# A change to a kernel

A Trainium2 kernel in raw Bass. Each change is traced through the code before it is run; then its result is given, and at the end why.

## The inputs

The reference program's inputs, by name, type and shape:

~~~text
L0_attn_x: float32 [16, 256, 128]
L0_attn_W_theta: float32 [32, 128]
L0_attn_W_phi: float32 [32, 128]
L0_attn_W_g: float32 [128, 128]
L0_ffn_w1_w: float32 [512, 128]
L0_ffn_w1_s: float32 [512]
L0_ffn_w2_w: float32 [512, 128]
L0_ffn_w2_s: float32 [512]
L0_ffn_h1_w: float32 [512, 512]
L0_ffn_h1_s: float32 [512]
L0_ffn_h2_w: float32 [512, 512]
L0_ffn_h2_s: float32 [512]
L0_ffn_w3_w: float32 [128, 512]
L0_ffn_w3_s: float32 [128]
L1_attn_W_Q: float32 [128, 128]
L1_attn_W_K: float32 [128, 128]
L1_attn_W_V: float32 [128, 128]
L1_attn_W_O: float32 [128, 128]
L1_ffn_Wr: float32 [8, 128]
L1_ffn_A: float32 [8, 64, 128]
L1_ffn_Bw: float32 [8, 128, 64]
~~~

## The kernel

This version passes the check below. Parts that the changes do not touch are left out, as marked.

~~~python
from contextlib import ExitStack
from dataclasses import dataclass, field
import numpy as np
import concourse.bass as bass
from concourse import mybir
F32 = mybir.dt.float32
F32R = mybir.dt.float32r
BF16 = mybir.dt.bfloat16
ALU = mybir.AluOpType
ACT = mybir.ActivationFunctionType
AX = mybir.AxisListType.X
NB = 16
S = 256
D = 128
HID = 512
NC = 8
TC = 512
NH = 16
DHEAD = 8
EPS = 1e-5
NEG = -1.0e30
SCALE = float(1.0 / np.sqrt(np.float32(DHEAD)))
PARTS = [(0, 1024), (1024, 3072), (3072, 5632)]
@dataclass
class Step:
    name: str
    n: int
    c: int = 0
    j: int = 0
    h: int = 0
    u: int = 0
    g: int = 0
    s: int = 0
    kind: str = ""
    b: int = 0
    b2: int = 0
    i: int = 0
    x: int = 0
    emptied: list = field(default_factory=list)
    emptied2: list = field(default_factory=list)
    given: object = None
    src: object = None
    at: dict = field(default_factory=dict)
    done: float = 0.0
TAKES = {
    "weights": [("V", 2.0, 2.1)], "scan": [("A", 1.9, 2.0)], "second_parts": [("V", 0.6, 0.6)],
    "flag": [("P", 0.1, 0.2), ("V", 0.1, 0.15)], "mark": [("P", 0.1, 0.1)],
    "stat": [("V", 1.39, 1.48)], "power": [("G", 1.02, 1.03)], "scaled": [("V", 0.07, 0.15)],
    "norm": [("V", 0.51, 0.6), ("G", 1.54, 1.57)], "norm_a": [("A", 1.54, 1.65)],
    "xtf": [("P", 0.36, 0.6), ("A", 0.48, 0.59), ("V", 0.6, 0.69)], "xta": [("P", 0.36, 0.6), ("A", 0.48, 0.59)],
    "xtp": [("P", 0.36, 0.6), ("A", 0.48, 0.59)],
    "up": [("P", 0.92, 1.07)], "silu": [("A", 0.57, 0.68)], "mul": [("V", 0.66, 0.75)],
    "split": [("A", 0.49, 0.6), ("V", 0.6, 0.69)], "hid": [("P", 0.92, 1.07)], "gelu": [("A", 0.69, 0.66)],
    "down": [("P", 0.92, 1.07)], "y": [("A", 0.57, 0.67)], "back": [("P", 0.37, 0.6), ("V", 0.6, 0.68)],
    "theta": [("P", 0.98, 1.05), ("A", 0.48, 0.57)], "phi": [("P", 0.44, 0.71), ("A", 0.32, 0.43)],
    "pg": [("P", 0.99, 1.06), ("A", 0.26, 0.36)], "att0": [("P", 1.08, 1.15), ("V", 0.6, 0.68)],
    "table": [("P", 1.1, 1.3), ("V", 0.6, 0.68)], "logit": [("P", 0.37, 0.55), ("V", 0.85, 0.95)],
    "tanh": [("A", 0.09, 0.2)], "gate": [("V", 0.14, 0.23)], "pick": [("G", 2.75, 2.82)], "pick_b": [("G", 1.25, 1.3)],
    "expert": [("P", 0.42, 0.6), ("V", 0.33, 0.41)],
    "qk": [("P", 0.95, 1.02), ("V", 1.9, 2.05)], "turned": [("G", 1.23, 1.27)],
    "cast0": [("A", 0.52, 0.62), ("S", 0.95, 0.95), ("D", 2.5)], "rest0": [("G", 1.11, 1.16)],
    "cast1": [("A", 0.52, 0.62), ("S", 0.95, 0.95), ("D", 2.5)],
    "rest1": [("G", 1.12, 1.16), ("S", 0.95, 0.95), ("D", 2.3)], "reloc": [("S", 2.95, 2.95), ("D", 3.6)],
    "value": [("P", 0.83, 1.05), ("A", 0.48, 0.59)], "vexp": [("A", 0.31, 0.41)], "ones": [("G", 2.64, 2.7)],
    "pass1": [("P", 0.35, 0.51), ("V", 0.868, 0.95)], "peak": [("V", 0.88, 1.0)],
    "max_out": [("P", 0.22, 0.29), ("V", 0.2, 0.27), ("S", 1.18, 1.18), ("D", 3.2)],
    "pass2": [("P", 0.18, 0.34), ("A", 0.69, 0.81), ("G", 0.59, 0.63)],
    "weigh": [("P", 0.79, 0.86), ("A", 0.27, 0.38)], "ot_out": [("S", 0.45, 0.45), ("D", 6.6)],
    "vl_in": [("S", 1.12, 1.12), ("D", 3.7)], "recip": [("V", 1.66, 1.74)], "norm_out": [("G", 0.68, 0.72)],
    "proj": [("P", 0.64, 0.71), ("V", 0.33, 0.41)], "store": [("S", 0.9, 0.9)], "sel": [("S", 0.5, 0.5)],
    "spread": [("P", 3.6, 3.8), ("V", 2.15, 2.3)],
}
HOPS = {"P": 0.06, "V": 0.04, "A": 0.04, "G": 0.08, "S": 0.05}
BESIDE = ("norm",)
KINDS = {"up": "r", "hid": "r", "down": "r", "pass1": "h", "pass2": "h"}
TABLES = {"silu": "silu", "gelu": "gelu", "pass2": "exp"}
AHEAD = 0.0
KEPT = 4
QUEUED = 1.5
LEAD = 14
QUEUE = [(0, 0), (0, 1), (0, 2)] + [(p, c - 3 * p) for c in range(3, NC) for p in (0, 1)] + [(1, 5), (1, 6), (1, 7)]
class Ring:
    def __init__(self, ids):
        self.ids, self.i = list(ids), -1
        self.free = {k: [] for k in self.ids}
    def get(self, order):
        while True:
            for k in range(len(self.ids)):
                i = self.ids[(self.i + 1 + k) % len(self.ids)]
                free = self.free[i]
                if free is not None and order.left(free) <= order.clock["P"] + AHEAD:
                    self.i = self.ids.index(i)
                    self.free[i] = None
                    return i, free
            yield
class Order:
    def __init__(self):
        self.steps, self.count = [], {}
        self.clock = dict.fromkeys("PVAGS", 0.0)
        self.lnr = Ring(range(3))
        self.xtr = Ring(range(2))
        self.sr = Ring((6, 7))
        self.gr = Ring(range(3))
        self.l0r = Ring(range(1))
        self.moer = Ring(range(2))
        self.xpr = Ring(range(2))
        self.rope = Ring(range(1))
        self.yr = Ring(range(1))
        self.bank = [[] for _ in range(6)]
        self.jobs = []
        self.l0_done = set()
        self.queue = list(QUEUE)
        self.ups = 0
        self.last_down = {}
        self.dead = []
        self.first = None
        self.turn = {"prep": 0, "reloc": 0, "peaks": 0, "probs": 0}
        self.qfree = [None] * KEPT
        self.vfree = [None] * KEPT
        self.otfree = [[], []]
        self.vcfree = [[], []]
        self.hmfree = []
        self.pbfree = [[], [], [], []]
        self.outs = [0] * NC
        self.table = self.pe = ""
        self.lay()
    def put(self, name, **k):
        n = self.count.get(name, 0)
        self.count[name] = n + 1
        st = Step(name, n, **k)
        self.steps.append(st)
        src = list(st.src) if isinstance(st.src, (list, tuple)) else [st.src]
        if name in ("hid", "down"):
            src = src[st.x:st.x + 2]
        ready = max([s.at["A"] if s.name in ("cast0", "cast1") else s.done for s in src if s is not None]
                    + [self.left(st.emptied)])
        later = self.left(st.emptied2)
        t = ready
        for i, (eng, us, *way) in enumerate(TAKES[name]):
            if eng == "D":
                t += us
                continue
            if eng == "P":
                kind = KINDS.get(name, "f")
                self.clock["P"] += 0.08 * (kind != "h" and self.pe == "h")
                self.pe = kind
            if eng == "A":
                table = "gelu" if name == "tanh" and self.table == "silu" else TABLES.get(name, self.table)
                self.clock["A"] += 1.29 * (table != self.table)
                self.table = table
            if i or name == "up":
                t = max(t, later - 0.45 * (name == "up"))
            s0 = max((ready if name in BESIDE else t) + HOPS[eng], self.clock[eng])
            self.note(eng, s0, s0 + us, name)
            self.clock[eng] = s0 + us
            t = st.at[eng] = s0 + way[0]
        st.done = max([t] + [st.at[e] for e in st.at if name in BESIDE])
        return st
    def note(self, eng, a, z, name):
        pass
    def left(self, steps):
        return max([s.at["A"] if s.name == "pass2" else s.at["V"] - 0.25 if s.name == "logit" else s.done
                    for s in steps or []] + [0.0])
    def add(self, prio, job):
        self.jobs.append((prio, len(self.steps), job))
    def run(self):
        while self.jobs:
            n = len(self.steps)
            self.jobs.sort(key=lambda j: (j[0]() if callable(j[0]) else j[0], j[1]))
            for j in list(self.jobs):
                if next(j[2], "end") == "end":
                    self.jobs.remove(j)
                if len(self.steps) > n:
                    break
            else:
                self.clock["P"] += 0.1
                assert self.clock["P"] < 1e4, "no job can go on"
    def until(self, t):
        while self.clock["P"] + AHEAD < t:
            yield
    def single(self):
        while True:
            ok = [b for b in range(6) if self.bank[b] is not None and self.left(self.bank[b]) <= self.clock["P"] + AHEAD]
            if ok:
                b = min(ok, key=lambda b: self.left(self.bank[b]))
                free, self.bank[b] = self.bank[b], None
                return b, free
            yield
    def pair(self, eng):
        while True:
            for b in (4, 2, 0):
                if self.clock[eng] < self.clock["P"] + QUEUED and self.bank[b] is not None and self.bank[b + 1] is not None and self.left(self.bank[b] + self.bank[b + 1]) <= self.clock["P"] + AHEAD:
                    return b
            yield
    def layer_norm(self, kind, c, src):
        i, free = yield from self.lnr.get(self)
        st = self.put("stat", kind=kind, c=c, i=i, emptied=free, src=src)
        yield from self.until(st.done - 0.5)
        st = self.put("power", kind=kind, c=c, i=i, src=st)
        yield from self.until(st.done - 0.3)
        if kind == "n":
            st = self.put("scaled", c=c, i=i, src=st)
        nm = self.put("norm_a" if kind == "n" else "norm", kind=kind, c=c, i=i, src=st)
        yield from self.until(nm.done)
        return i, nm
    def feed(self, s, box):
        p, c = box["ffn"]
        while p and c not in self.l0_done:
            yield
        i, nm = yield from self.layer_norm("f", c, None)
        b, free = yield from self.sr.get(self)
        xt = self.put("xtf", c=c, s=s, i=i, b=b, emptied=free, src=nm)
        self.lnr.free[i] = [xt]
        self.sr.free[b] = [xt]
        box["xt"] = xt
    def next_feed(self, s):
        if not self.queue:
            return None
        box = {"ffn": self.queue.pop(0)}
        self.add(1, self.feed(s, box))
        return box
    def stream(self, s):
        box = self.next_feed(s)
        while box:
            p, c = box["ffn"]
            first = (p, c) == QUEUE[0]
            while "xt" not in box:
                yield
            xt = box["xt"]
            yield from self.until(xt.done)
            parts, last = [], None
            for j in range(4):
                b, free = yield from self.single()
                b2, free2 = yield from self.single()
                g, gfree = yield from self.gr.get(self)
                mm = self.put("up", c=c, j=j, s=s, b=b, b2=b2, emptied=free, emptied2=free2, src=xt)
                si = self.put("silu", c=c, j=j, b=b, i=g, emptied=gfree, src=mm)
                h = self.put("mul", c=c, j=j, b=b2, i=g, src=si)
                self.bank[b], self.bank[b2] = [si], [h]
                if last is not None:
                    parts.append(self.put("split", c=c, j=j - 1, s=s, g=0, i=last.i, src=last))
                    self.gr.free[last.i] = [parts[-1]]
                last = h
                if first and j < 2:
                    self.put("weights", j=1 + j)
                if first and j > 1:
                    self.put("scan", j=j - 2)
            parts.append(self.put("split", c=c, j=3, s=s, g=0, i=h.i, src=h))
            self.gr.free[h.i] = [parts[-1]]
            box = self.next_feed(s)
            for lay in range(2):
                nxt = []
                for j in range(4):
                    b, free = yield from self.single()
                    for x in (0, 2):
                        yield from self.until(parts[x + 1].done)
                        mm = self.put("hid", c=c, j=j, x=x, g=lay, s=s, b=b, emptied=free, src=parts)
                        if not x:
                            yield
                    ge = self.put("gelu", c=c, j=j, g=lay, b=b, src=mm)
# ... lines 261 to 266 left out
                if first and lay == 0:
                    self.put("second_parts")
                    b, free = yield from self.sr.get(self)
                    self.sr.free[b] = [self.put("flag", b=b, emptied=free)]
                    self.put("mark")
                    for x in range(2):
                        b, free = yield from self.sr.get(self)
                        self.sr.free[b] = [self.put("table", x=x, b=b, emptied=free)]
            b, free = yield from self.single()
            for x in (0, 2):
                yield from self.until(parts[x + 1].done)
                mm = self.put("down", c=c, s=s, x=x, b=b, emptied=free, src=parts)
                if not x:
                    yield
            self.last_down[s] = mm
# ... lines 282 to 286 left out
    def ending(self, p, c, b, mm):
        _, free = yield from self.yr.get(self)
        y = self.put("y", c=c, b=b, src=mm, emptied=free)
        self.bank[b] = [y]
        yield from self.until(y.done)
        b, free = yield from self.sr.get(self)
        bk = self.put("back", c=c, b=b, emptied=free, src=y)
        self.sr.free[b] = [bk]
        self.yr.free[0] = [bk]
        self.add(2, self.first_moe(c, bk) if p else self.attn0(c, bk))
    def normed_T(self, kind, c, src):
        yield from self.until(src.done - 0.5)
        i, nm = yield from self.layer_norm(kind, c, src)
        x, xfree = yield from self.xtr.get(self)
        b, free = yield from self.sr.get(self)
        xt = self.put("xta", c=c, i=i, x=x, b=b, emptied=free, emptied2=xfree, src=nm)
        self.lnr.free[i] = [xt]
        self.sr.free[b] = [xt]
        yield from self.until(xt.done)
        return x, xt
    def attn0(self, c, src):
        sr = self.sr
        x, xt = yield from self.normed_T("a", c, src)
        q, qfree = yield from self.l0r.get(self)
        b, free = yield from sr.get(self)
        th = self.put("theta", c=c, x=x, b=b, emptied=free, emptied2=qfree, src=xt)
        sr.free[b] = [th]
# ... lines 314 to 317 left out
        self.xtr.free[x] = [ph]
        yield from self.until(ph.done)
        b, free = yield from sr.get(self)
        mm = self.put("pg", c=c, b=b, emptied=free, emptied2=qfree, src=ph)
        sr.free[b] = [mm]
        yield from self.until(mm.done)
        b, free = yield from sr.get(self)
        o = self.put("att0", c=c, b=b, emptied=free, src=(mm, th))
        self.l0r.free[q] = [o]
        sr.free[b] = [o]
        yield from self.until(o.done)
        self.l0_done.add(c)
    def moe(self, c, src, kind):
        x, xt = yield from self.normed_T(kind, c, src)
        n, nfree = yield from self.moer.get(self)
        b, free = yield from self.sr.get(self)
        lg = self.put("logit", c=c, x=x, i=n, b=b, emptied=free, emptied2=nfree, src=xt)
        self.sr.free[b] = [lg]
# ... lines 336 to 341 left out
        out = []
        for h, p in enumerate((wb, wb2)):
            yield from self.until(p.done)
            b, free = yield from self.sr.get(self)
# ... lines 346 to 348 left out
        self.xtr.free[x] = self.moer.free[n] = out
        return o
    def first_moe(self, c, src):
        o = yield from self.moe(c, src, "m")
        yield from self.prepare(c, o)
    def prepare(self, c, src):
        sr = self.sr
# ... lines 356 to 360 left out
        b, free = yield from sr.get(self)
        xt = self.put("xtp", c=c, i=i, x=x, b=b, emptied=free, emptied2=xfree, src=nm)
        self.lnr.free[i] = [xt]
        sr.free[b] = [xt]
# ... lines 365 to 367 left out
        for side in (1, 0):
            if a is not None:
                yield from self.until(a.at["G"] - 1.0)
            b, free = yield from sr.get(self)
# ... lines 372 to 380 left out
        self.rope.free[0] = []
        b, free = yield from sr.get(self)
        va = self.put("value", c=c, x=x, b=b, emptied=free)
        sr.free[b] = [va]
        self.xpr.free[x] = [va]
        for h in range(2):
            self.add(6, self.attend(2 * c + h, a, va))
    def opening(self):
        for n in range(KEPT):
            m = 1 if n < 3 else 2
            while len(self.dead) < m:
                yield
            yield from self.until(self.dead[m - 1].done)
            self.qfree[n] = self.vfree[n] = [self.put("ones", i=n, x=m, src=self.dead[m - 1])]
        self.put("sel")
    def attend(self, u, prep, va):
        while self.turn["reloc"] != u or self.qfree[u % KEPT] is None:
            yield
        yield from self.until(max(self.left(self.qfree[u % KEPT]), prep.done - 0.5))
        rl = self.put("reloc", u=u, c=u // 2, emptied=self.qfree[u % KEPT], src=prep)
        self.qfree[u % KEPT] = None
        self.turn["reloc"] += 1
        self.add(self.lead, self.peaks(u, rl))
        while self.vfree[u % KEPT] is None:
            yield
        yield from self.until(self.left(self.vfree[u % KEPT]))
        self.put("vexp", u=u, src=va, emptied=self.vfree[u % KEPT])
        self.vfree[u % KEPT] = None
    def lead(self):
        return 5.5 if self.count.get("pass1", 0) < self.count.get("pass2", 0) + LEAD else 6.5
    def peaks(self, u, rl):
        while self.turn["peaks"] != u:
            yield
        yield from self.until(rl.done)
        for i in range(8):
            k = yield from self.pair("V")
            p1 = self.put("pass1", u=u, g=i, src=rl, b=k, emptied=self.bank[k] + self.bank[k + 1])
            self.bank[k] = self.bank[k + 1] = [p1]
            yield
        self.turn["peaks"] += 1
        self.add(3.5, self.maxima(u, p1))
    def maxima(self, u, p1):
        yield from self.until(p1.done - 0.3)
        pk = self.put("peak", u=u, src=p1, emptied=self.hmfree)
        yield from self.until(pk.done)
        b, free = yield from self.sr.get(self)
        mx = self.put("max_out", u=u, b=b, emptied=free, src=pk)
        self.hmfree = [mx]
        self.sr.free[b] = [mx]
        yield from self.until(mx.done)
        self.add(6, self.probs(u, mx))
    def probs(self, u, mx):
        while self.turn["probs"] != u or len(self.dead) < 2:
            yield
        ps = []
# ... lines 436 to 456 left out
    def weigh(self, u, g):
        b, free = yield from self.sr.get(self)
        w = self.put("weigh", u=u, g=g, b=b, emptied=free, emptied2=self.otfree[u % 2])
        self.sr.free[b] = [w]
        self.pbfree[2 * g % 4] = self.pbfree[2 * g % 4 + 1] = [w]
        self.last_weigh = w
# ... lines 463 to 481 left out
        b, free = yield from self.sr.get(self)
        o = self.put("proj", c=u // 2, u=u, b=b, emptied=free, src=on)
        self.vcfree[u % 2] = [o]
        self.sr.free[b] = [o]
# ... lines 486 to 490 left out
    def lay(self):
        self.put("weights", j=0)
        self.add(3, self.stream(0))
        self.add(3, self.stream(1))
        self.add(4, self.opening())
        self.run()
class Once:
    def __init__(self, e, seen=None):
        self.e, self.seen = e, dict(seen or {})
    def wait_ge(self, sem, n):
        if n > 0 and self.seen.get(id(sem), 0) < n:
            self.e.wait_ge(sem, n)
            self.seen[id(sem)] = n
def build(nc, I, out):
    order = Order()
    with ExitStack() as ctx:
        def sb(name, shape, dt=F32):
            return ctx.enter_context(nc.sbuf_tensor(name, shape, dt))
        def sem(name):
            return ctx.enter_context(nc.semaphore(name))
        X = sb("X", [128, 32, D])
        IDN = sb("IDN", [128, 128])
        IDB = sb("IDB", [128, 128], BF16)
        IM = sb("IM", [128, 2, 128], BF16)
        MK = sb("MK", [128, 2, 2, 128], BF16)
        SC = sb("SC", [128, 17])
        TH = sb("TH", [128, 32])
        PG = sb("PG", [128, 160])
        WR = sb("WR", [128, 8])
        WQ = sb("WQ", [128, 3, 128])
        WO = sb("WO", [128, 128])
        COS = sb("COS", [128, S])
        SIN = sb("SIN", [128, S])
        MHALF = sb("MHALF", [128, 4])
        ST = sb("ST", [128, 3, 4, 6])
        MV = sb("MV", [128, 3, 4, 2])
        VE = sb("VE", [128, 3, 4])
        RS = sb("RS", [128, 3, 4])
        NR = sb("NR", [128, 3, 4])
        XN = sb("XN", [128, 3, 4, 128])
        XT = sb("XT", [128, 2, TC])
        TOP = sb("TOP", [128, 2, 2, 8])
        WHO = sb("WHO", [128, 2, 2, 8], mybir.dt.uint32)
        BOTH = sb("BOTH", [1, 2, 2, 2], mybir.dt.uint32)
        DF = sb("DF", [128, 2, 2])
        TT = sb("TT", [128, 2, 2])
        GS = sb("GS", [128, 2, 2, 2])
        PT = sb("PT", [128, 8, 128])
        WT = sb("WT", [128, 2, 128])
        WB = sb("WB", [128, 2, 2, 128])
        FL = sb("FL", [128, 3])
        FS = sb("FS", [128, 4])
        FI = sb("FI", [1, 1], mybir.dt.int32)
        Y = sb("Y", [128, TC])
        THT = sb("THT", [32, TC])
        PH = sb("PH", [128, 4, 160])
        MM = sb("MM", [32, 2, 128])
        XP = sb("XP", [128, 2, TC])
        AE = XT[:, 0, :].rearrange("p (k d) -> p k d", k=4)
        BT = XT[:, 1, :].rearrange("p (k d) -> p k d", k=4)
        MASKS = XP[:, 0, :].rearrange("p (k d) -> p k d", k=4)
        RA = sb("RA", [128, 2, TC])
        MX = sb("MX", [128, 2, 3, NH])
        HM = sb("HM", [128, 2, 2, NH], BF16)
        MT = sb("MT", [32, 2, S], BF16)
        def staged(stack, name, shape, dt=F32):
            return stack.enter_context(nc.sbuf_tensor(name, shape, dt))
# ... lines 558 to 560 left out
        VS = sb("VS", [128, 32, 128])
        CB = sb("CB", [128, 2, 3, TC], BF16)
        first = ExitStack()
        XH, XL, PH_, PL_ = {}, {}, {}, {}
# ... lines 565 to 570 left out
        G = staged(first, "G", [128, 3, TC])
        WH = staged(first, "WH", [128, 5632], F32R)
        WL = staged(first, "WL", [128, 5632], F32R)
        first.close()
        QS, KS, VA = {}, {}, {}
# ... lines 576 to 579 left out
        PB = sb("PB", [128, 4, 3, 2, 128])
        OT = [sb(f"OT{n}", [128, 4, S]) for n in range(2)]
        VC = sb("VC", [128, 2, S])
        LC = sb("LC", [128, 2, S])
        SEL = sb("SEL", [128, 8, 128])
        PSA = ctx.enter_context(nc.psum_tensor("PSA", [128, 8, 512], F32))
        DQ = nc.dram_tensor("dq", [NB, 6, 2, 8, 8, S], BF16)
        DKK = nc.dram_tensor("dk", [NB, 6, 2, 8, 8, S], BF16)
        DO = nc.dram_tensor("do", [NB, 4, 32, 4, S], F32)
# ... lines 589 to 611 left out
        v_turn, v_mx, v_peak, v_mt, v_rc = (sem(n) for n in ("v_turn", "v_mx", "v_peak", "v_mt", "v_rc"))
        g_c, g_rs, g_xn, g_ones, g_wb, g_turn, g_rest, g_sel, g_on = (
            sem(n) for n in ("g_c", "g_rs", "g_xn", "g_ones", "g_wb", "g_turn", "g_rest", "g_sel", "g_on"))
        xin = I["x"].rearrange("b (c p) d -> p (b c) d", p=128)
        xout = out.rearrange("b (c p) d -> p (b c) d", p=128)
        n_w4 = 10 * 16
        n_dk = 6 * 16
        def bank(i):
            return PSA[:, i, :]
        def chunk(c):
            return X[:, 4 * c:4 * c + 4, :].rearrange("p a d -> p (a d)")
        def cut(t, k):
            return t[:, TC * k:TC * k + TC]
        nth_down, k = {}, 0
        for st in order.steps:
            if st.name == "down" and st.x:
                k += 1
                nth_down[id(st)] = k
        x_age, ages, nth_x, k = {}, {}, {}, 0
        for st in order.steps:
            ages[id(st)] = x_age.get(st.c, 0)
            if st.name in ("back", "att0", "expert", "proj"):
                k += 1
                x_age[st.c] = nth_x[id(st)] = k
        def emptied(w, steps):
            for st in steps:
                m = st.n + 1
                if st.name == "xtf":
                    w.wait_ge(v_xl, m)
                elif st.name == "xta":
                    w.wait_ge(a_xt, m)
                elif st.name == "xtp":
                    w.wait_ge(a_xp, m)
                elif st.name == "silu":
                    w.wait_ge(a_silu, m)
                elif st.name == "mul":
                    w.wait_ge(v_h, m)
                elif st.name == "split":
                    w.wait_ge(v_lo, m)
                elif st.name == "y":
                    w.wait_ge(a_y, m)
                elif st.name in ("back", "att0", "expert", "proj"):
                    w.wait_ge(v_x, nth_x[id(st)])
                elif st.name == "flag":
                    w.wait_ge(v_flag, m)
                elif st.name == "theta":
                    w.wait_ge(a_theta, m)
                elif st.name == "phi":
                    w.wait_ge(a_phi, m)
                elif st.name == "pg":
                    w.wait_ge(a_pg, m)
                elif st.name == "logit":
                    w.wait_ge(v_who, 2 * m)
                elif st.name == "table":
                    w.wait_ge(v_table, m)
                elif st.name == "qk":
                    w.wait_ge(v_turn, 3 * m - 1)
                elif st.name == "value":
                    w.wait_ge(a_value, m)
                elif st.name == "max_out":
                    w.wait_ge(v_mt, m)
                elif st.name == "pass1":
                    w.wait_ge(v_mx, m)
                elif st.name == "pass2":
                    w.wait_ge(a_prob, m)
                elif st.name == "weigh":
                    w.wait_ge(a_ot, m)
                elif st.name == "spread":
                    w.wait_ge(v_on, 2)
                else:
                    assert False, st.name
        def wh_done(w, part):
            if part == 0:
                w.wait_ge(v_wh, 1)
            else:
                w.wait_ge(a_wh, part)
        def ffns_dead(w, n):
            for st in order.dead[:n]:
                w.wait_ge(p_down, nth_down[id(st)])
        def tensor(e, w, steps, lo):
            def term(o, col, hi, low, part, first, last):
                e.matmul(o, WH[:, col:col + 128], hi, start=first, stop=False)
                if lo:
                    w.wait_ge(v_wl, part + 1)
                    e.matmul(o, WL[:, col:col + 128], hi, start=False, stop=False)
                return e.matmul(o, WH[:, col:col + 128], low, start=False, stop=last)
            for st in steps:
                n, c, b, u, g = st.n, st.c, st.b, st.u, st.g
# ... lines 700 to 710 left out
                elif st.name == "up":
# ... lines 712 to 714 left out
                    emptied(w, st.emptied)
                    term(bank(b), 128 * j, XH[st.s][:, :], XL[st.s][:, :], 0, True, True).then_inc(p_up, 1)
                    emptied(w, st.emptied2)
                    term(bank(st.b2), 512 + 128 * j, XH[st.s][:, :], XL[st.s][:, :], 0, True, True).then_inc(p_up, 1)
                elif st.name == "hid":
                    H, L = PH_[st.s, "ab"[g]], PL_[st.s, "ab"[g]]
# ... lines 721 to 728 left out
                elif st.name == "down":
                    H, L = PH_[st.s, "a"], PL_[st.s, "a"]
# ... lines 731 to 733 left out
                        t = term(bank(b), 5120 + 128 * k, cut(H, k), cut(L, k), 2, k == 0, k == 3)
                    if st.x:
                        t.then_inc(p_down, 1)
                elif st.name == "back":
                    w.wait_ge(a_y, st.src.n + 1)
                    emptied(w, st.emptied)
                    for j in range(4):
                        t = e.transpose(PSA[:, b, 128 * j:128 * j + 128], Y[:, 128 * j:128 * j + 128], IDN[:, :])
                    t.then_inc(p_back, 1)
                elif st.name == "flag":
                    w.wait_ge(v_sec, 2)
                    w.wait_ge(g_c, 1)
                    emptied(w, st.emptied)
                    e.matmul(PSA[0:1, b, 0:1], FL[:, 0:1], FS[:, 3:4], start=True, stop=True).then_inc(p_flag, 1)
                elif st.name == "theta":
                    w.wait_ge(a_xt, st.src.n + 1)
                    w.wait_ge(s_w[4], n_w4)
                    emptied(w, st.emptied)
                    e.matmul(PSA[0:32, b, :], TH[:, :], XT[:, st.x, :], start=True, stop=True).then_inc(p_theta, 1)
                elif st.name == "phi":
                    emptied(w, st.emptied)
                    for j in range(2):
                        k = 2 * st.h + j
                        t = e.matmul(PSA[:, b, 160 * j:160 * j + 160], XT[:, st.x, 128 * k:128 * k + 128], PG[:, :],
                                     start=True, stop=True)
                    t.then_inc(p_phi, 1)
                elif st.name == "pg":
                    w.wait_ge(a_phi, st.src.n + 1)
                    emptied(w, st.emptied)
                    for h in range(2):
                        for j in range(2):
                            k = 2 * h + j
                            t = e.matmul(PSA[0:32, b, 128 * h:128 * h + 128], PH[:, k, 0:32], PH[:, k, 32:160],
                                         start=(j == 0), stop=(j == 1))
                    t.then_inc(p_pg, 1)
                elif st.name == "att0":
                    w.wait_ge(a_pg, st.src[0].n + 1)
                    w.wait_ge(a_theta, st.src[1].n + 1)
                    emptied(w, st.emptied)
                    for k in range(4):
                        t = e.matmul(PSA[:, b, 128 * k:128 * k + 128], THT[:, 128 * k:128 * k + 128],
                                     MM[:, k // 2, :], start=True, stop=True)
                    t.then_inc(p_att0, 1)
                elif st.name == "logit":
                    w.wait_ge(a_xt, st.src.n + 1)
                    w.wait_ge(s_w[4], n_w4)
                    emptied(w, st.emptied)
                    for h in range(2):
                        t = e.matmul(PSA[:, b, 8 * h:8 * h + 8],
                                     XT[:, st.x, 256 * h:256 * h + 1].to_broadcast([128, 128]), WR[:, :],
                                     start=True, stop=True)
                    t.then_inc(p_logit, 1)
                elif st.name == "table":
                    w.wait_ge(s_w[4], n_w4)
                    emptied(w, st.emptied)
                    for k in range(4):
                        R = slice(64 * st.x, 64 * st.x + 64)
                        t = e.matmul(PSA[:, b, 128 * k:128 * k + 128], AE[R, k, :], BT[R, k, :], start=True, stop=True)
                    t.then_inc(p_table, 1)
                elif st.name == "expert":
                    w.wait_ge(g_wb, 4 * st.src.n + 2 * st.h + 2)
                    emptied(w, st.emptied)
                    for k in range(2):
                        m = 256 * st.h + 128 * k
                        t = e.matmul(PSA[:, b, 128 * k:128 * k + 128], XT[:, st.x, m:m + 128], WB[:, st.i, st.h, :],
                                     start=True, stop=True)
                    t.then_inc(p_expert, 1)
                elif st.name == "qk":
                    w.wait_ge(a_xp, st.src.n + 1)
                    w.wait_ge(s_w[4], n_w4)
                    emptied(w, st.emptied)
                    e.matmul(bank(b), WQ[:, g, :], XP[:, st.x, :], start=True, stop=True).then_inc(p_qk, 1)
                elif st.name == "value":
                    emptied(w, st.emptied)
                    for k in range(4):
                        t = e.matmul(PSA[:, b, 128 * k:128 * k + 128], XP[:, st.x, 128 * k:128 * k + 128], WQ[:, 2, :],
                                     start=True, stop=True)
                    t.then_inc(p_value, 1)
                elif st.name == "pass1":
                    K, Q = KS[u % KEPT], QS[u % KEPT]
                    w.wait_ge(s_qs[u % KEPT], 64 * (u // KEPT + 1))
                    w.wait_ge(g_c, 4)
                    emptied(w, st.emptied)
                    for k in range(2):
                        for h in range(2):
                            e.matmul(PSA[:, b + h, 0:384].rearrange("p (t k) -> p t k", t=3)[:, 0::2, 64 * k:128],
                                     IM[64 * h:64 * h + 64, k, :], MK[64 * h:64 * h + 64, k, :, 64 * k:128],
                                     start=(k == 0), stop=False, skip_group_check=True)
                    for h in range(2):
                        e.matmul(PSA[:, b + h, 0:128], Q[64 * h:64 * h + 48, g, 0:128], K[64 * h:64 * h + 48, g, 0:128],
                                 start=False, stop=False, skip_group_check=True)
                    for h in range(2):
                        t = e.matmul(PSA[:, b + h, 128:384], Q[64 * h:64 * h + 48, g, 128:256],
                                     K[64 * h:64 * h + 48, g, :], start=False, stop=True, skip_group_check=True)
                    t.then_inc(p_pass1, 1)
                elif st.name == "max_out":
                    w.wait_ge(v_peak, 3 * st.src.n + 3)
                    emptied(w, st.emptied)
                    T = PSA[0:32, b, 0:128].bitcast(BF16)
                    for k in range(2):
                        t = e.transpose(T[:, 128 * k:128 * k + 128], HM[:, k, :, :].rearrange("p m h -> p (m h)"),
                                        IDB[:, :])
                    t.then_inc(p_max, 1)
                elif st.name == "pass2":
                    K, Q = KS[u % KEPT], QS[u % KEPT]
                    w.wait_ge(s_m[u % KEPT], 32 * (u // KEPT + 1))
                    emptied(w, st.emptied)
                    for k in range(2):
                        for h in range(2):
                            o = PSA[:, b + h, 0:384].rearrange("p (t q) -> p t q", t=3)
                            t = e.matmul(o[:, 1, :] if k else o[:, 0::2, :],
                                         K[64 * h:64 * h + 50, g, 128 * k:128 * k + 128],
                                         Q[64 * h:64 * h + 50, g, 128 * k:256], start=(k == 0), stop=True,
                                         skip_group_check=True)
                    t.then_inc(p_pass2, 1)
                elif st.name == "weigh":
                    V = VA[u % KEPT]
                    w.wait_ge(g_sel, 8 * u + 2 * g + 2)
                    w.wait_ge(a_vexp, u + 1)
                    emptied(w, st.emptied)
                    for k in range(2):
                        for v in range(4):
                            P = PB[:, (2 * g + v // 2) % 4, :, v % 2, :]
                            t = e.matmul(PSA[32 * v:32 * v + 32, b, 128 * k:256], V[:, k, 4 * g + v, :],
                                         P[:, 1, :] if k else P[:, 0::2, :], start=(k == 0), stop=(k == 1))
                    t.then_inc(p_weigh, 1)
                elif st.name == "spread":
                    w.wait_ge(a_ot, st.src.n + 1)
                    w.wait_ge(s_sel, 16)
                    emptied(w, st.emptied)
                    for k in range(2):
                        for q in range(4):
                            t = e.matmul(PSA[:, b, 256 * k:256 * k + 256], SEL[:, 4 * k + q, :], OT[u % 2][:, q, :],
                                         start=(q == 0), stop=(q == 3))
                    t.then_inc(p_spread, 1)
                elif st.name == "proj":
                    if st.src.name == "spread":
                        w.wait_ge(v_on, 2)
                    else:
                        w.wait_ge(g_on, st.src.n + 1)
                    emptied(w, st.emptied)
                    for k in range(2):
                        t = e.matmul(PSA[:, b, 128 * k:128 * k + 128], VC[:, u % 2, 128 * k:128 * k + 128], WO[:, :],
                                     start=True, stop=True)
                    t.then_inc(p_proj, 1)
        def vector(e, w):
            for st in order.steps:
                n, c, b, i, u, g = st.n, st.c, st.b, st.i, st.u, st.g
                if st.name == "stat":
                    w.wait_ge(s_x[c], 16)
                    w.wait_ge(v_x, ages[id(st)])
                    for s in st.emptied:
                        w.wait_ge({"xtf": p_xtf, "xta": p_xta, "xtp": p_xtp}[s.name], s.n + 1)
                    for j in range(4):
                        t = e.bn_stats(ST[:, i, j, :], X[:, 4 * c + j, :])
                    t.then_inc(v_stat, 1)
                    w.wait_ge(v_stat, 3 * n + 1)
                    for j in range(4):
                        t = e.bn_aggr(MV[:, i, j, :], ST[:, i, j, :])
                    t.then_inc(v_stat, 1)
                    w.wait_ge(v_stat, 3 * n + 2)
                    e.tensor_scalar(VE[:, i, :], MV[:, i, :, 1], EPS, None, ALU.add).then_inc(v_stat, 1)
                elif st.name == "scaled":
                    w.wait_ge(g_rs, st.src.n + 1)
                    e.scalar_tensor_tensor(out=NR[:, i, :], in0=MV[:, i, :, 0], scalar=-1.0, in1=RS[:, i, :],
                                           op0=ALU.mult, op1=ALU.mult).then_inc(v_nr, 1)
                elif st.name == "norm":
                    w.wait_ge(g_rs, st.src.n + 1)
                    for j in range(2, 4):
                        t = e.tensor_scalar(XN[:, i, j, :], X[:, 4 * c + j, :], MV[:, i, j, 0:1], RS[:, i, j:j + 1],
                                            ALU.subtract, ALU.mult)
                    t.then_inc(v_xn, 1)
                elif st.name == "xtf":
                    w.wait_ge(a_xh, n + 1)
                    e.tensor_tensor(XL[st.s][:, :], bank(b), XH[st.s][:, :], ALU.subtract).then_inc(v_xl, 1)
                elif st.name == "mul":
                    w.wait_ge(p_up, 2 * n + 2)
                    w.wait_ge(a_silu, n + 1)
                    w.wait_ge(s_w[0], 32)
                    e.scalar_tensor_tensor(out=G[:, i, :], in0=bank(b), scalar=SC[:, 4 + st.j:5 + st.j],
                                           in1=G[:, i, :], op0=ALU.mult, op1=ALU.mult).then_inc(v_h, 1)
                elif st.name == "split":
                    dst, h = "aba"[g], (G[:, i, :] if g == 0 else bank(b))
                    w.wait_ge(a_hi, n + 1)
                    e.tensor_tensor(cut(PL_[st.s, dst], st.j), h, cut(PH_[st.s, dst], st.j),
                                    ALU.subtract).then_inc(v_lo, 1)
                elif st.name == "back":
                    w.wait_ge(p_back, n + 1)
                    w.wait_ge(v_x, ages[id(st)])
                    e.scalar_tensor_tensor(out=chunk(c), in0=bank(b), scalar=0.5, in1=chunk(c), op0=ALU.mult,
                                           op1=ALU.add).then_inc(v_x, 1)
# ... lines 925 to 945 left out
                elif st.name == "second_parts":
                    w.wait_ge(a_scan, 3)
                    e.tensor_scalar(FS[:, 0:3], FL[:, :], 0.0, None, ALU.not_equal).then_inc(v_sec, 1)
                    w.wait_ge(v_sec, 1)
                    e.tensor_reduce(FL[:, 0:1], FS[:, 0:3], AX, ALU.max).then_inc(v_sec, 1)
                elif st.name == "flag":
                    w.wait_ge(p_flag, 1)
# ... lines 953 to 958 left out
                elif st.name == "logit":
# ... lines 960 to 962 left out
                    for h in range(2):
                        e.max(TOP[:, i, h, :], PSA[:, b, 8 * h:8 * h + 8]).then_inc(v_top, 1)
                    for h in range(2):
                        w.wait_ge(v_top, 2 * n + h + 1)
# ... lines 967 to 974 left out
                elif st.name == "qk":
# ... lines 976 to 978 left out
                    for k, T in enumerate((COS, SIN)):
                        T = T[:, :].rearrange("p (o s) -> p o s", o=1).to_broadcast([128, 2, S])
# ... lines 981 to 984 left out
                elif st.name == "pass1":
                    w.wait_ge(p_pass1, n + 1)
                    e.tensor_reduce(MX[:, u % 2, :, :].rearrange("p t (l g) -> p l t g", l=2)[:, :, :, g],
                                    PSA[:, b:b + 2, 0:384].rearrange("p l (t k) -> p l t k", t=3), AX,
                                    ALU.max).then_inc(v_mx, 1)
                elif st.name == "peak":
                    M = MX[:, u % 2, :, :]
                    w.wait_ge(v_mx, st.src.n + 1)
                    for s in st.emptied:
                        w.wait_ge(p_max, s.n + 1)
                    e.tensor_tensor(M[:, 1, :], M[:, 1, :], M[:, 2, :], ALU.max).then_inc(v_peak, 1)
                    w.wait_ge(v_peak, 3 * n + 1)
                    e.tensor_scalar(HM[:, :, 0, :], M[:, 0:2, :], -1.0, None, ALU.mult).then_inc(v_peak, 1)
# ... lines 998 to 1015 left out
        def scalar(e, w):
            for st in order.steps:
                n, c, b, i, u, g = st.n, st.c, st.b, st.i, st.u, st.g
                if st.name == "norm_a":
# ... lines 1020 to 1079 left out
                elif st.name == "xtp":
                    w.wait_ge(p_xtp, n + 1)
                    w.wait_ge(g_c, 4)
                    for s in st.emptied2:
                        w.wait_ge(p_value, s.n + 1)
# ... lines 1085 to 1098 left out
                elif st.name == "vexp":
                    w.wait_ge(a_value, st.src.n + 1)
                    w.wait_ge(g_ones, min(u, KEPT - 1) + 1)
                    for s in st.emptied:
                        if s.name == "weigh":
# ... lines 1104 to 1121 left out
        def gpsimd(e, w):
            e.memset(FS[:, 3:4], 1.0).then_inc(g_c, 1)
            e.memset(MHALF[:, :], -0.5).then_inc(g_c, 1)
            for st in order.steps:
                n, c, i, u, g = st.n, st.c, st.i, st.u, st.g
                if st.name == "power":
                    w.wait_ge(g_c, 2)
                    w.wait_ge(v_stat, 3 * st.src.n + 3)
                    e.tensor_tensor(RS[:, i, :], VE[:, i, :], MHALF[:, :], ALU.pow).then_inc(g_rs, 1)
                elif st.name == "norm":
# ... lines 1132 to 1135 left out
                    t.then_inc(g_xn, 1)
                elif st.name == "mark":
                    w.wait_ge(s_w[0], 32)
                    e.tensor_copy(IDB[:, :], IDN[:, :])
                    w.wait_ge(s_w[4], n_w4)
                    e.tensor_copy(IM[:, :, :].rearrange("p a q -> p (a q)"),
                                  MASKS[:, 0:2, :].rearrange("p a q -> p (a q)")).then_inc(g_c, 1)
                    for k in range(2):
                        t = e.tensor_copy(MK[:, :, k, :], MASKS[:, 2:4, :])
                    t.then_inc(g_c, 1)
                elif st.name == "ones":
                    ffns_dead(w, st.x)
                    e.memset(KS[i][:, :, :], 1.0)
                    e.memset(VA[i][:, :, :, :], 1.0).then_inc(g_ones, 1)
                elif st.name in ("pick", "pick_b"):
                    h = 0 if st.name == "pick" else 1
                    if h == 0:
# ... lines 1153 to 1158 left out
                        w.wait_ge(g_wb, 4 * n)
                    for k, to in enumerate((WB[:, i, h, :], WT[:, h, :])):
                        t = e.tensor_tensor(to, PT[:, bass.ds(who[2 * h + k], 1), :].rearrange("p o d -> p (o d)"),
                                            GS[:, i, h, k:k + 1].to_broadcast([128, 128]), ALU.mult)
# ... lines 1163 to 1174 left out
                elif st.name == "pass2":
                    P = PB[:, n % 4, 0:2, :, :].rearrange("p t l q -> p (t l) q")
# ... lines 1177 to 1182 left out
        def sync(e, w):
# ... lines 1184 to 1198 left out
            def spread(st, part):
                for h in range(2):
                    to = (DQ, DKK)[st.g][2 * st.c + h, places[st.g][part]].rearrange("t l w g s -> (l w g) t s")
                    m = to.shape[1]
                    e.dma_start(to, CB[:, st.g, part, S * h:S * h + S].rearrange("p (o s) -> p o s", o=1).to_broadcast(
                        [128, m, S])).then_inc(s_dk[st.c % 2][st.g], 16)
            for st in order.steps:
                n, c, u = st.n, st.c, st.u
                if st.name == "cast0":
# ... lines 1208 to 1215 left out
                elif st.name == "reloc":
                    for side in range(2):
                        w.wait_ge(s_dk[c % 2][side], n_dk * (c // 2 + 1))
                    w.wait_ge(g_ones, min(u, KEPT - 1) + 1)
                    for s in st.emptied:
                        if s.name == "pass2":
# ... lines 1222 to 1248 left out
        block = ctx.enter_context(nc.Block())
        split = next(i for i, st in enumerate(order.steps) if st.name == "mark")
        @block.sync
        def _(e):
            sync(e, Once(e))
        @block.tensor
        def _(e):
            w = Once(e)
            tensor(e, w, order.steps[:split], True)
            w.wait_ge(v_flag, 1)
            some = e.value_load(FI[0:1, 0:1], min_val=0, max_val=128)
            with e.If(some < 1):
                tensor(e, Once(e, w.seen), order.steps[split:], False)
            with e.Else():
                tensor(e, Once(e, w.seen), order.steps[split:], True)
        @block.vector
        def _(e):
            vector(e, Once(e))
        @block.scalar
        def _(e):
            scalar(e, Once(e))
        @block.gpsimd
        def _(e):
            gpsimd(e, Once(e))
def kernel(**inputs):
    import concourse.bacc as bacc
    from concourse.bass_utils import run_bass_kernel_spmd
    w = {k: np.ascontiguousarray(v) for k, v in inputs.items()}
    T = lambda a: np.ascontiguousarray(a.T)
    def rows(a):
        return np.ascontiguousarray(a.reshape(-1, 128, a.shape[1]).transpose(1, 0, 2).reshape(128, -1))
    arrays = {"x": w["L0_attn_x"]}
    arrays["w5"] = np.concatenate([T(w["L0_ffn_w1_w"]), T(w["L0_ffn_w2_w"]), rows(T(w["L0_ffn_h1_w"])),
# ... lines 1282 to 1295 left out
    rows2 = np.arange(128).reshape(2, 64)
    both = lambda a: np.concatenate([a[rows2].transpose(1, 0, 2)] * 2, axis=0)
    arrays["masks"] = np.concatenate([both(np.eye(128, dtype=f32)), both(np.triu(np.full((128, 128), NEG, f32), 1))],
                                     axis=1)
# ... lines 1300 to 1308 left out
    arrays["sin"] = (np.sin(ang).astype(f32)[:, d // 2] * np.where(d % 2, f32(-1), f32(1))).T
    arrays = {k: np.ascontiguousarray(v) for k, v in arrays.items()}
    nc = bacc.Bacc("TRN2", target_bir_lowering=False, num_devices=1)
    I = {k: nc.dram_tensor(f"in_{k}", v.shape, mybir.dt.from_np(v.dtype), kind="ExternalInput").ap()
         for k, v in arrays.items()}
    out = nc.dram_tensor("out_0", (NB, S, D), F32, kind="ExternalOutput").ap()
    build(nc, I, out)
    r = run_bass_kernel_spmd(nc, [{f"in_{k}": v for k, v in arrays.items()}], core_ids=[0])
    return r.results[0]["out_0"]
~~~

## The check

Each version is built for the chip and then run in the instruction-level simulator with its race detector on. The run must end, and the outputs must be finite and agree with the reference within bounds. A version can fail by a data race, a semaphore race, a deadlock, NaN or inf, wrong values, a read of memory that it has not written, or a refusal by the build. The simulator fills memory that was never written with NaN and refuses most reads of bytes that still belong to an earlier tile. The race detector takes semaphore waits and drains, with what follows from them, as order. Queue order serves between TensorE's matmuls and transposes, except in the row-tile case below; on another engine it does not order a compute instruction's write after an earlier compute instruction's read, whatever the distance. It also counts as data races, when nothing orders them, two engines on one PSUM bank and 32-partition quadrant, reads included; two matmuls from different row tiles of one tiling mode into one bank and quadrant; and two Pool instructions in which different Q7 cores both read or both write the same 16 partitions, the cores being counted from each operand's start partition. A wait on an engine's compute instruction covers its earlier compute instructions. Most reads of SBUF or PSUM bytes last written under another tensor's name are refused, padding included.

## Change 1, to the kernel above

~~~diff
--- before.py
+++ after.py
@@ -78,6 +78,7 @@
 KEPT = 4
 QUEUED = 1.5
 LEAD = 14
+FILLED = 0.65
 QUEUE = [(0, 0), (0, 1), (0, 2)] + [(p, c - 3 * p) for c in range(3, NC) for p in (0, 1)] + [(1, 5), (1, 6), (1, 7)]
 class Ring:
     def __init__(self, ids):
@@ -123,6 +124,7 @@
         self.pbfree = [[], [], [], []]
         self.outs = [0] * NC
         self.table = self.pe = ""
+        self.idle_from = 0.0
         self.lay()
     def put(self, name, **k):
         n = self.count.get(name, 0)
@@ -151,11 +153,24 @@
             if i or name == "up":
                 t = max(t, later - 0.45 * (name == "up"))
             s0 = max((ready if name in BESIDE else t) + HOPS[eng], self.clock[eng])
+            if eng == "P":
+                self.fill(s0)
+                self.idle_from = s0 + us
             self.note(eng, s0, s0 + us, name)
             self.clock[eng] = s0 + us
             t = st.at[eng] = s0 + way[0]
         st.done = max([t] + [st.at[e] for e in st.at if name in BESIDE])
         return st
+    def fill(self, t):
+        free = {b: f for b, f in [*enumerate(self.bank), *self.sr.free.items()] if f}
+        if not free or t - self.idle_from < 0.5:
+            return
+        b = min(free, key=lambda b: self.left(free[b]))
+        n = int((t - max(self.idle_from, self.left(free[b]) + 0.1) - 0.3) * FILLED / 0.06)
+        if n > 3:
+            k = self.count.get("keep", 0)
+            self.count["keep"] = k + 1
+            self.steps.insert(-1, Step("keep", k, x=n, b=b, emptied=free[b]))
     def note(self, eng, a, z, name):
         pass
     def left(self, steps):
@@ -826,6 +841,11 @@
                         t = e.matmul(PSA[:, b + h, 128:384], Q[64 * h:64 * h + 48, g, 128:256],
                                      K[64 * h:64 * h + 48, g, :], start=False, stop=True, skip_group_check=True)
                     t.then_inc(p_pass1, 1)
+                elif st.name == "keep":
+                    w.wait_ge(g_c, 4)
+                    emptied(w, st.emptied)
+                    for _ in range(st.x):
+                        e.matmul(PSA[:, b, 0:128], IDB[:, :], IDB[:, :], start=True, stop=True)
                 elif st.name == "max_out":
                     w.wait_ge(v_peak, 3 * st.src.n + 3)
                     emptied(w, st.emptied)
~~~

### Trace

1. The hunks, in order.
 - `FILLED = 0.65` is a planning constant.
 - `self.idle_from = 0.0` is planner state, set before `lay()`.
 - In `put`, each step with a "P" part calls `self.fill(s0)` and then sets `idle_from = s0 + us`.
 - `fill` picks a free PSUM bank (0-5 from `self.bank`, 6-7 from `sr`) and inserts a `Step("keep")` just before the step being planned.
 - `tensor` gains a `keep` branch. It waits for `g_c` at 4 and for the bank's `emptied` list, then runs `st.x` bf16 matmuls of IDB with IDB into `PSA[:, b, 0:128]`. It increments nothing.

2. Bookkeeping of the insertion. `self.steps.append(st)` comes before the engine loop, so `insert(-1, ...)` lands directly ahead of the current step. Steps carry their own `n` from `self.count`, so no other step is renumbered. The maps keyed by `id(st)` in `build` are made after planning, so they hold.

3. Is the chosen bank really free? Rings set `self.free[i] = None` when a bank is taken, and `single` sets `self.bank[b] = None`; both are dropped by `if f`. `pair` leaves the old list in place until `pass1` is put, so `keep` may take that same bank. It then precedes `pass1` on TensorE, whose own `start=(k == 0)` matmuls follow. The Trainium skill's PSUM page says matmuls complete in program order, so the later owner overwrites the filler.

4. Are the old readers of the bank finished? `emptied(w, st.emptied)` with the bank's list waits on the last reader, for example `xtf` through `v_xl` or `mul` through `v_h`. The later owner waits on that same list. Only TensorE touches the bank in between, so there is no cross-engine conflict here.

5. Operands. IDB is `[128, 128]` BF16, the output is 128 fp32 columns of one bank, and each matmul has `start=True, stop=True`. These are legal shapes. IDB is written by `e.tensor_copy(IDB[:, :], IDN[:, :])` under `mark` on gpsimd. The two later increments bring `g_c` from 2 (the two memsets) to 4. A wait for 4 covers the IDB copy.

6. That wait raises a question: can a `keep` be planned before `mark`? Nothing in `fill` tests for it. It needs a non-empty free list, an idle stretch of at least 0.5, and `n > 3`. The start of the schedule is run by hand from `TAKES`.
 - V: `weights` ends at 2.04; `stat` 0 runs 2.04-3.43 and `stat` 1 to 4.82.
 - G: `power` 0 runs 3.60-4.62; `norm` 0 is done near 6.28.
 - `xtf` 0: P runs 6.34-6.70, A to about 7.46, V to about 8.21, done near 8.30. Then `self.sr.free[b] = [xt]` makes bank 6 a non-empty candidate with `left` = 8.30.

7. Stream 0 next puts its ups. Six empty single banks and three G slots let j = 0, 1, 2 go without a yield.
 - P: up 0 runs 8.36-9.28, up 1 to 10.20, up 2 to 11.12.
 - V: `mul` 0 ends near 10.85; `weights` j=1 at 12.85; `mul` 1 at 13.51; `split` 0 near 14.1; `weights` j=2 near 16.1; `mul` 2 and `split` 1 near 17.4.
 At j = 3 two banks are available, but `self.gr.get` needs slot 0 of three, freed by `split` 0 at about 14.2.

8. While up 3 is held, `xtf` 1 can go on P at about 11.12-11.48. Its V part queues behind 17.4, so stream 1 cannot put an up meanwhile. When up 3 is put, `s0` is about 14.2 and `idle_from` about 11.5. Bank 6 has `left` 8.30, so n is about (14.2 - 11.5 - 0.3) * 0.65 / 0.06, roughly 26. That exceeds 3 by a wide margin, so a `keep` stands ahead of up 3. The earlier candidates, at up 0 and `xtf` 1, fail the gap test or give a negative n.

9. Does `mark` depend on what comes after that `keep`? `mark` is put in stream 0 under `if first and lay == 0`, after the four j trips of `hid`. By itself it waits only on `s_w[0]` and `s_w[4]`. However, gpsimd runs `order.steps` in order, so every earlier `power` and `norm` must finish first.

10. Which of those precede it? `box = self.next_feed(s)` after up 3 adds the third feed at priority 1. Its `stat` (n = 2) is put after `mul` 3 and `split` 3, on V near 19.4-20.8. `power` follows once the P clock passes about 20.3. The eight `hid` steps take 0.92 each, and the second of j = 0 waits for `parts[3].done` near 19.5, so several trips remain. There is a `yield` in each trip, and priority 1 runs ahead of 3. So `power` 2 stands before `mark`.

11. The waits on the machine:
 - TensorE stops at `keep` on `w.wait_ge(g_c, 4)`. Three ups have been issued, so `p_up` reaches 6.
 - VectorE reaches `mul` 3, `w.wait_ge(p_up, 2 * n + 2)` with n = 3, that is 8, and stops.
 - `stat` 2 lies behind it, so `v_stat` stays at 6 or below.
 - gpsimd stops at `power` 2, `w.wait_ge(v_stat, 3 * st.src.n + 3)`, that is 9.
 - `mark` lies behind that, so `g_c` stays at 2.
 The cycle is closed: TensorE on gpsimd, gpsimd on VectorE, VectorE on TensorE.

12. Could the times be off enough to break this? The gap rests on a 2.0 us `weights` step on V against a 0.77 us threshold, so modest errors do not remove it. `stat` 2 comes after `mul` 3 by the code's order alone. Left-out lines in `stream`, `vector` and `gpsimd` may add work, but none printed raises `g_c` earlier. `flag` needs only `g_c` at 1, which is consistent with `mark` coming later.

13. Weighing. Bank ownership, reader waits and operands of the filler hold. The fault is the wait for IDB placed on TensorE before gpsimd can reach the copy. It follows from queue order on every schedule and is met early, before any output. The forecast is a hang.

Verdict before the run: it deadlocks (chance of passing: 5 in 100).

### Result

The version deadlocked.

~~~text
DeadlockException: Deadlock detected!
simulate(): machine quiescent with 52 timeline(s) still parked — deadlock:
  core 0 I-12451: parked on SemWait { wait: SyncWait { sync_type: semaphore, id: 134, ant_name: Some("p_up"), wait_mode: sem_ge_imm, wait_value: Some(8), wait_reg: None }, receive_overhead_ns: 11 }
  core 0 I-14694: parked on SemWait { wait: SyncWait { sync_type: semaphore, id: 134, ant_name: Some("p_up"), wait_mode: sem_ge_imm, wait_value: Some(7), wait_reg: None }, receive_overhead_ns: 4 }
  core 0 I-16365: parked on SemWait { wait: SyncWait { sync_type: semaphore, id: 174, ant_name: Some("v_stat"), wait_mode: sem_ge_imm, wait_value: Some(9), wait_reg: None }, receive_overhead_ns: 35 }
[cut]
~~~

## Trying a fix

Step 11 found this: `p_up` at 8 is `mul` 3 and `v_stat` at 9 is `power` 2. `p_up` at 7 is likely `silu` 3; the rest is cut. `fill` must plan no `keep` until `mark`, which supplies IDB, is planned; gating there keeps the wait and operand.

~~~diff
--- before.py
+++ after.py
@@ -164,5 +164,5 @@
     def fill(self, t):
         free = {b: f for b, f in [*enumerate(self.bank), *self.sr.free.items()] if f}
-        if not free or t - self.idle_from < 0.5:
+        if not self.count.get("mark") or not free or t - self.idle_from < 0.5:
             return
         b = min(free, key=lambda b: self.left(free[b]))
~~~

Every `keep` now follows `mark`, so its waits name only earlier steps. `put` counts `mark` before its own `fill`, but `flag` directly precedes it and leaves no gap. Fillers now reach the attention phase: a 128-row filler may share a bank with the 64-row `pass1` or 32-row `att0` under queue order alone. These are different tiling modes, so a race seems unlikely, though this ran nowhere before. Chance of passing: 82 in 100.

The patched version passed the check.

The passing run shows that the hang is gone once no filler stands before `mark`, and that the fillers the plan places after it raise no race here; the patched version was not run on a chip. The patch cures the fault. It gives up every filler before `mark`, the idle stretch ahead of up 3 included. Another place to mend is gpsimd: the IDB copy itself waits only on `s_w[0]`, so it could be moved ahead of `power` 2 with its own count; that was not run.

## Why change 1 failed

The deciding rule comes from the code: each engine takes its part of `order.steps` in order, so a wait must name only work that can be reached without anything queued behind it. Before the change, the printed TensorE wait for `g_c` at 4 stood in `pass1`, after `mark`. A chip would hang too; the Trainium skill's page on debugging hangs lists an unsatisfiable set of semaphore waits as a cause. Not run on a chip.

The trace in hindsight. The trace's forecast was right, and by the right cause; steps 8 to 11 decide it.

Step 10 is false in "V near 19.4-20.8" and "`parts[3].done` near 19.5". It drops the V part of `xtf` 1 and the second `scan` on A. Recounted, `split` 3 is done near 20.80, `stat` 2 holds V about 20.71-22.10, and `power` may follow from about 21.69, not 20.3. The order stands, as `hid` still needs several trips.

Step 12 is false in "0.77 us threshold" for this gap: `idle_from` binds there, not `left`, so `n > 3` needs 0.3 + 4·0.06/0.65 = 0.67.

The result settles step 12's doubt about left-out lines: they do not raise `g_c` early enough to free TensorE. The patched version's pass also bears out steps 3 to 5 on the bank, its readers and the operands, for the fillers after `mark`.

To carry over. When a scheduler inserts filler work that waits on a one-time setup semaphore, find the first place where it can be inserted and check that the engine raising that semaphore can get there without anything queued behind the filler.
